# A change to a kernel

A Trainium2 kernel in Tile for eight cores. Each change is traced through the code before it is run; then its result is given, and at the end why.

## The inputs

From the reference program:

~~~python
kernel_name = 'mk_adj_ffn_d1_adj_r2_55d0ba'
~~~

The reference program's inputs, by name, type and shape, before any split over the cores:

~~~text
x: bfloat16 [4096, 256]
adj: bfloat16 [4096, 4096]
L0_gnn_W: bfloat16 [256, 256]
L0_gnn_b: bfloat16 [256]
L0_ffn_W_fc1: bfloat16 [512, 256]
L0_ffn_b_fc1: bfloat16 [512]
L0_ffn_W_in: bfloat16 [2048, 512]
L0_ffn_conv_w: bfloat16 [1024, 4]
L0_ffn_conv_b: bfloat16 [1024]
L0_ffn_W_xproj: bfloat16 [64, 1024]
L0_ffn_W_dt: bfloat16 [1024, 32]
L0_ffn_b_dt: bfloat16 [1024]
L0_ffn_A_log: bfloat16 [1024, 16]
L0_ffn_D: bfloat16 [1024]
L0_ffn_W_out: bfloat16 [512, 1024]
L0_ffn_W_fc2: bfloat16 [256, 512]
L0_ffn_b_fc2: bfloat16 [256]
~~~

## The kernel

This version passes the check below. Parts that the changes do not touch are left out, as marked.

~~~python
from concourse import mybir, bass
F32 = mybir.dt.float32
BF = mybir.dt.bfloat16
ALU = mybir.AluOpType
AF = mybir.ActivationFunctionType
ET = mybir.EngineType
# ... lines 7 to 13 stand in the diff
        "L0_ffn_conv_w": (AX, None),
        "L0_ffn_conv_b": (AX,),
        "L0_ffn_W_xproj": (None, AX),
        "L0_ffn_W_dt": (AX, None),
        "L0_ffn_b_dt": (AX,),
        "L0_ffn_A_log": (AX, None),
        "L0_ffn_D": (AX,),
    }
class Buf:
    def __init__(self, tag):
        self.tag, self.users, self.held = tag, [], False
class Node:
    def __init__(self, flex, opts, fn, deps, pos, acq, rel, dma, lat, grp):
        self.flex = flex
        self.opts, self.fn, self.deps, self.pos = opts, fn, deps, pos
        self.acq, self.rel, self.dma, self.lat, self.grp = acq, rel, dma, lat, grp
        self.start = self.end = self.done = None
        self.eng = None
class Sched:
# ... lines 33 to 35 left out
    def add(self, eng, cost, fn, deps=(), pos=0.0, acq=(), rel=(), dma=0, lat=0, grp=None, coll=False, behind=None, after=0):
        opts = eng if isinstance(eng, dict) else {eng: cost}
        n = Node(isinstance(eng, dict), opts, fn, [d for d in deps if d is not None], pos, list(acq), list(rel), dma, lat, grp)
        n.coll, n.behind, n.after = coll, behind, after
# ... lines 40 to 43 left out
    def run(self):
# ... lines 45 to 57 left out
        while pend:
# ... lines 59 to 115 left out
            if pend:
                if not events:
                    raise RuntimeError("no schedule: %s %s %s %s" % (used, lock, [(b.tag, [(u.fn.__code__.co_firstlineno, u.pos, u.done) for u in b.users]) for b in relq if b.tag == "m"], [(m.pos, m.fn.__code__.co_firstlineno, m.opts, [b.tag for b in m.acq]) for m in pend[:8]]))
# ... lines 119 to 121 left out
    def fits(self, n, used):
        need = {}
        for b in n.acq:
            need[b.tag] = need.get(b.tag, 0) + 1
        return not any(used[k] + v > self.caps[k] for k, v in need.items())
def kernel(tc, ins, outs):
# ... lines 128 to 130 left out
    Wg, bg = ins["L0_gnn_W"], ins["L0_gnn_b"]
    Wfc1, bfc1 = ins["L0_ffn_W_fc1"], ins["L0_ffn_b_fc1"]
    Win = ins["L0_ffn_W_in"]
    cw, cb_ = ins["L0_ffn_conv_w"], ins["L0_ffn_conv_b"]
    Wx, Wdt, bdt = ins["L0_ffn_W_xproj"], ins["L0_ffn_W_dt"], ins["L0_ffn_b_dt"]
# ... lines 136 to 142 stand in the diff
    add = sd.add
    with tc.sbuf_pool(name="sb", bufs=1) as sb, tc.psum_pool(name="ps", bufs=1) as ps, \
            tc.tile_pool(name="dr", bufs=1, space=bass.MemoryType.DRAM) as dr:
        def mt(shape, dt=F32, name="m"):
            return ps.tile(shape, dt, name=name, tag="m", bufs=CAP["m"])
        def wt(tag, shape, dt=BF, name=None):
            return sb.tile(shape, dt, name=name or tag, tag=tag, bufs=CAP[tag])
        def ct(name, shape, dt=F32):
            return sb.tile(shape, dt, name=name)
        idn = ct("idn", [128, 128], BF)
        nc.gpsimd.memset(idn[:], 0.0)
        nc.gpsimd.affine_select(out=idn[:], in_=idn[:], compare_op=ALU.not_equal, fill=1.0,
                                base=0, pattern=[[-1, 128]], channel_multiplier=1)
        ones = ct("ones", [128, 1], BF)
        nc.vector.memset(ones[:], 1.0)
        onesr = ct("onesr", [1, H], BF)
# ... lines 159 to 182 left out
        WxT = ct("WxT", [128, 64], BF)
        Wd = ct("Wd", [128, 128], BF)
        bdr = ct("bdr", [1, 128], BF)
        Aneg = ct("Aneg", [128, 16])
        Wo = ct("Wo", [128, 8, 256], BF)
        hl = ct("hl", [128, 16])
        mv = ct("mv", [128, NG, 2])
        lnv = ct("lnv", [128, NG])
        lrs = ct("lrs", [128, NG])
        lsum = ct("lsum", [128, NG])
        cwn = ct("cwn", [128, 4], BF)
        cbn = ct("cbn", [128, 1], BF)
        dpn = ct("dpn", [128, 1], BF)
        wxn = ct("wxn", [64, 128], BF)
        wdn = ct("wdn", [128, 32], BF)
        aln = ct("aln", [128, 16], BF)
        bf1 = ct("bf1", [128, 4], BF)
        cwf = ct("cwf", [128, 4])
# ... lines 201 to 209 stand in the diff
            def op():
                o = mk()
                st["o"] = o
                st["cm"] = tc.collective(replica_groups=RG, shared_outs=[o[part]], sems=1)
                st["cc"] = st["cm"].__enter__()
            def trig():
                cc, o = st["cc"], st["o"]
                (sem,) = cc.sems
                inc = cc.remote_dma_broadcast_einops(o[part], src()[part], remote_sem=sem, **kw)
                cc.wait_inc(sem, inc, acquire=[o[part]])
                st["cm"].__exit__(None, None, None)
                R[key] = o
                R["trig", key] = cc.last_trigger
            cb = Buf("c")
            a = add("G", 60, op, list(opn_deps), pos, acq=list(acq) + [cb], dma=1, lat=300, after=900)
            n = add("G", 60, trig, list(deps) + [a], pos, rel=list(rel) + [cb], dma=nbytes, lat=500, coll=True)
# ... lines 226 to 228 left out
        def load(q, fn, nbytes, pos, deps=(), acq=(), k=1):
            return add(q, 460 * k, fn, deps, pos, acq=acq, dma=nbytes, lat=1300)
        LD = []
        def qload(o, i):
            d = nc.sync.dma_start(out=o, in_=i)
            if len(LD) > 1:
                tc.add_manual_dep(d.ins, LD[-2].ins.name, mybir.DependencyInfo(
                    mybir.DependencyClass.Sync, mybir.DependencyReason.DATA), reason="short DMA queue")
            LD.append(d)
        def qadd(fn, deps, pos, nbytes, acq=(), rel=(), **kw):
            q = Buf("dq")
            return add("S", 460, fn, deps, pos, acq=list(acq) + [q], rel=list(rel) + [q], dma=nbytes, lat=1300, **kw)
# ... lines 241 to 250 left out
                def f(g=g, hh=hh):
                    t = R["an", g, hh] = wt("bc", [128, 2048], name="an")
                    nc.sync.dma_start(out=t[:], in_=rows(adj, g, slice(hh * 2048, hh * 2048 + 2048), pid))
# ... lines 254 to 256 left out
            def f(g=g):
                nc.sync.dma_start(out=xs[:, 8 * g:8 * g + 8, :],
                                  in_=x[1024 * g:1024 * g + 1024, :].rearrange("(p r) f -> p r f", r=8))
            ld_xs.append(load("S", f, 512 << 10, -97))
        stn = []
        for g in range(NG):
            def f(g=g):
                st = sb.tile([128, 6], F32, name="st", tag="st", bufs=2)
                nc.vector.bn_stats(st[:], xo[:, g, :])
                nc.vector.bn_aggr(mv[:, g, :], st[:])
# ... lines 267 to 271 left out
        for g in range(NG):
            for q in range(4):
                mb = Buf("m")
# ... lines 275 to 281 left out
                def f2(e, g=g, q=q):
# ... lines 283 to 292 left out
        def cp(e, o, i):
            if e == "A":
                nc.scalar.copy(o, i)
            else:
                ENG[e].tensor_copy(o, i)
        n1 = add("A", 220, lambda: nc.scalar.activation(lrs[:], R["rs"][:], AF.Ln, bias=onef[:]), rsn[-1:], -95, rel=[rsb])
        n_ds = add("A", 220, lambda: nc.scalar.activation(dself[:], lrs[:], AF.Exp, scale=-0.5), [n1], -94)
        n2 = add("V", 80, lambda: nc.vector.tensor_tensor(lsum[:], lnv[:], lrs[:], ALU.add), [n1, lnv_n], -95)
        n3 = add("A", 220, lambda: nc.scalar.activation(sc[:, :, 0], lsum[:], AF.Exp, scale=-0.5), [n2], -95)
        n4 = add("V", 80, lambda: nc.vector.scalar_tensor_tensor(sc[:, :, 1], mv[:, :, 0], -1.0, sc[:, :, 0],
                                                                 ALU.mult, ALU.mult), [n3], -95)
# ... lines 304 to 306 left out
        def wload(key, shape, mk, nbytes, deps, tag="bc", q=False):
# ... lines 308 to 320 left out
            def f():
                for o, i in pairs:
                    nc.sync.dma_start(out=o, in_=i)
            return load("S", f, nbytes, wpos, deps, k=len(pairs))
        l_wg = wload("wgn", [128, 2, 256], lambda t: [(t[:], Wg[:, :].rearrange("(a p) f -> p a f", p=128))], 131072, [n_sc])
        l_bg = cload([(bgb[:], bg[None, :].to_broadcast([128, 256]))], 65536, [n_sc])
# ... lines 327 to 331 left out
        l_s2 = cload([(wxn[:], Wx[:, :]), (wdn[:], Wdt[:, :]), (aln[:], Alog[:, :]), (bdr[:], bdt[None, :]),
# ... lines 333 to 335 left out
            def f(e, b=b):
                s0, s1 = scall[:, b % 8, b // 8, 0:1], scall[:, b % 8, b // 8, 1:2]
                if e == "A":
                    nc.scalar.activation(xs[:, b, :], xs[:, b, :], AF.Identity, bias=s1, scale=s0)
                else:
                    ENG[e].tensor_scalar(xs[:, b, :], xs[:, b, :], s0, s1, ALU.mult, ALU.add)
            xsn.append(add({"V": 260, "A": 493, "G": 540}, 0, f, [n_sc, ld_xs[b // 8]], -80 + .01 * b))
        xson = [add({"V": 260}, 0, lambda e, g=g: ENG[e].tensor_scalar(
            xso[:, g, :], xo[:, g, :], sc[:, g, 0:1], sc[:, g, 1:2], ALU.mult, ALU.add), [n4], -93 + g) for g in range(NG)]
        def pe_ev(mmcost, mm, evcosts, ev, deps, pos, rel=(), acq2=(), rel2=()):
            b = Buf("m")
            a = add("T", mmcost, mm, deps, pos, acq=[b], rel=rel)
            return add(evcosts, 0, ev, [a], pos, rel=[b] + list(rel2), acq=acq2)
        def f():
            tw = R["tw"] = mt([128, 2, 2, 128], BF, name="tw")
            for a in range(2):
                for k in range(2):
                    nc.tensor.transpose(tw[:, k, a, :], R["wgn"][:, a, k * 128:(k + 1) * 128], idn[:])
        n_wg = pe_ev(260, f, {"V": 330, "A": 600}, lambda e: cp(e, WgT[:].rearrange("p k (a o) -> p k a o", a=2), R["tw"][:]),
                     [l_wg], -78, rel=[nb["wgn"]])
        def f():
            tw = R["tw2"] = mt([128, 4, 2, 128], BF, name="tw2")
            for uz in range(2):
                for m in range(4):
                    nc.tensor.transpose(tw[:, m, uz, :], R["wu_n"][:, uz, m * 128:(m + 1) * 128], idn[:])
# ... lines 361 to 364 left out
        n_wi = pe_ev(560, f, {"V": 640, "A": 920}, evw, [l_wu], -77, rel=[nb["wu_n"]],
                     acq2=[wTb])
        def f():
            wps = R["wps"] = mt([128, 2, 256], F32, name="wps")
            for k in range(2):
                for m in range(4):
                    nc.tensor.matmul(wps[:, k, :], lhsT=R["fc1n"][:, m, k * 128:(k + 1) * 128],
                                     rhs=R["winT"][:, m, :, :].rearrange("p a b -> p (a b)"), start=(m == 0), stop=(m == 3))
        n_uz = pe_ev(1000, f, {"V": 600, "A": 600}, lambda e: cp(e, Wuz[:], R["wps"][:]), [n_wi, l_f1], -76, rel=[nb["fc1n"], wTb])
        def f():
            bps = R["bps"] = mt([128, 2], F32, name="bps")
            for uz in range(2):
                for m in range(4):
                    nc.tensor.matmul(bps[:, uz:uz + 1], lhsT=R["winT"][:, m, uz, :], rhs=bf1[:, m:m + 1],
                                     start=(m == 0), stop=(m == 3))
        n_buz = pe_ev(250, f, {"V": 100, "A": 220}, lambda e: cp(e, buz[:], R["bps"][:]), [n_wi, l_s1], -76, rel=[wTb])
        def f():
            nc.vector.tensor_copy(cwf[:], cwn[:])
            for k in range(4):
                nc.vector.tensor_scalar(dgw[:, k, :], idn[:], cwf[:, k:k + 1], None, ALU.mult)
            nc.vector.tensor_copy(cbt[:], cbn[:])
        n_cw = add("V", 800, f, [l_s1], -75)
        def f():
            nc.vector.tensor_copy(dpf[:], dpn[:])
            nc.vector.tensor_scalar(dgD[:], idn[:], dpf[:], None, ALU.mult)
        n_dp = add("V", 350, f, [l_s2], -74)
        def f():
            t3 = R["tw3"] = mt([128, 64], BF, name="tw3")
            nc.tensor.transpose(t3[:], wxn[:], idn[0:64, 0:64])
        n_wx = pe_ev(100, f, {"V": 150, "A": 300}, lambda e: cp(e, WxT[:], R["tw3"][:]), [l_s2], -74)
        def f():
            t4 = R["tw4"] = mt([32, 128], BF, name="tw4")
            nc.tensor.transpose(t4[:], wdn[:], idn[:])
        def f2(e):
            cp(e, Wd[0:32, :], R["tw4"][:])
            cp(e, Wd[64:96, :], R["tw4"][:])
        n_wd = pe_ev(100, f, {"V": 300}, f2, [l_s2], -73)
        n_ae = add("A", 220, lambda: nc.scalar.activation(aex[:], aln[:], AF.Exp), [l_s2], -73)
        n_an = add("V", 80, lambda: nc.vector.tensor_scalar(Aneg[:], aex[:], -1.0, None, ALU.mult), [n_ae], -73)
        f2b = Buf("bc")
        n_wo = []
        def outw(gate):
# ... lines 407 to 411 left out
            l_wo = [wload(("won", j), [128, 4, 512], lambda t, j=j: [(t[:], Wout[:, j * 512:(j + 1) * 512].rearrange(
                "(a p) c -> p a c", p=128))], 524288, [gate], q=True) for j in range(2)]
            def f():
                tw = R["tw5"] = mt([128, 4, 2, 128], BF, name="tw5")
                for a in range(2):
                    for m in range(4):
                        nc.tensor.transpose(tw[:, m, a, :], R["fc2n"][:, a, m * 128:(m + 1) * 128], idn[:])
            def ev2(e):
                R["f2T"] = wt("bc", [128, 4, 256], name="wld")
                cp(e, R["f2T"][:], R["tw5"][:].rearrange("p m a o -> p m (a o)"))
            n_f2 = pe_ev(560, f, {"A": 920}, ev2, [l_f2], 0.2, rel=[nb["fc2n"]], acq2=[f2b])
            for cpr in range(4):
                def f(cpr=cpr):
                    wop = R["wop", cpr] = mt([128, 2, 256], F32, name="wop")
                    for j in range(2):
                        for m in range(4):
                            cl = (cpr % 2) * 256 + j * 128
                            nc.tensor.matmul(wop[:, j, :], lhsT=R["won", cpr // 2][:, m, cl:cl + 128],
                                             rhs=R["f2T"][:, m, :], start=(m == 0), stop=(m == 3))
                n_wo.append(pe_ev(1000, f, {"A": 600},
# ... lines 432 to 448 stand in the diff
                for k in range(2):
                    def f(k=k, q=q):
                        if k == 0 and q == 0:
                            R["gs", c] = ps.tile([128, 2, RW], F32, name="gs", tag="g", bufs=1)
                        gs = R["gs", c]
                        for jb in range(q * 8, q * 8 + 8):
                            nc.tensor.matmul(gs[:, k, :], lhsT=xs[:, jb, k * 128:(k + 1) * 128],
                                             rhs=adjT[:, gr, jb, sl], start=(jb == 0 and k == 0), stop=False,
                                             skip_group_check=True)
                        if q == 3:
                            nc.tensor.matmul(gs[:, k, :], lhsT=xso[sl, gr, k * 128:(k + 1) * 128], rhs=idn[sl, sl],
                                             start=False, stop=True, skip_group_check=True)
                    prev = add("T", 500, f, [prev] + xsn[q * 8:q * 8 + 8] + ([xson[gr]] if q == 3 else []) +
                               [evac[gr, q]], p0 + .0001 * (k + 2 * q), acq=[gb] if k == 0 and q == 0 else [])
            p = p0 + .001
            gstb, mb = Buf("gst"), Buf("m")
            def f():
                R["gst", c] = wt("gst", [128, 2, RW])
                nc.scalar.copy(R["gst", c][:], R["gs", c][:])
            n = add("A", 270, f, [prev], p, acq=[gstb], rel=[gb])
            def f():
                xp = R["xp", c] = mt([128, 256], F32, name="xp")
                for k in range(2):
# ... lines 472 to 491 stand in the diff
                nc.scalar.activation(rstd[sl], rstd[sl], AF.Exp, scale=-0.5)
            n5 = add("A", 450, f, [n], p)
            xnb, mb2, xtb = Buf("xn"), Buf("m"), Buf("xt")
            def f():
                xn = R["xn", c] = wt("xn", [128, 256])
                nc.vector.tensor_scalar(xn[sl], R["x1", c][sl], R["m2", c][sl, 0:1], R["rstd", c][sl], ALU.subtract, ALU.mult)
            n = add("V", 320, f, [n5], p, acq=[xnb], rel=[x1buf])
            def f():
                xtp = R["xtp", c] = mt([128, 2, RW], BF, name="xtp")
                for k in range(2):
                    nc.tensor.transpose(xtp[:, k, :], R["xn", c][sl, k * 128:(k + 1) * 128], idn[sl, sl])
            n = add("T", 150, f, [n], p, acq=[mb2], rel=[xnb])
            def f():
                R["xt", c] = wt("xt", [128, 2, RW])
                nc.scalar.copy(R["xt", c][:], R["xtp", c][:])
            n = n_xt = add("A", 270, f, [n], p, acq=[xtb], rel=[mb2])
            evb = Buf("ev")
            nev = N["ev", c] = coll(("ev", c), lambda: wt("ev", [128, 8, 2, RW]), lambda: R["xt", c], [n], [n5], p,
                                    4096 * RW, acq=[evb], rel=[xtb], repeat="R p k t -> S p R k t")
            urb = B["ur", c] = Buf("ur")
            def f():
                ur = R["ur", c] = wt("ur", [128, 3 + T])
# ... lines 514 to 521 stand in the diff
            for h in range(nh_):
                mb = Buf("m")
                def f(h=h):
                    uu = R["uu", c, h] = mt([128, H], F32, name="uu")
                    for k in range(2):
                        nc.tensor.matmul(uu[:].rearrange("p (i r) -> p i r", r=8), lhsT=Wuz[:, k, 0:128],
                                         rhs=evh(h, k), start=(k == 0), stop=(k == 1))
                n = add("T", 500, f, [nev, n_uz], p, acq=[mb], rel=[evb])
                def f(h=h):
                    nc.scalar.activation(R["ur", c][:, 3 + h * H:3 + (h + 1) * H], R["uu", c, h][:], AF.Identity,
                                         bias=buz[:, 0:1])
                N["uu", c, h] = N["uul", c] = add("A", 580, f, [n, nh, n_buz], p, rel=[mb])
            usb, zsb, Pb = Buf("us"), Buf("zs"), Buf("P")
            B["us", c], B["zs", c] = usb, zsb
            g = ("silu", c)
            cvb = {}
            for h in range(nh_):
                cvb[h] = Buf("m")
                def f(h=h):
                    cv = R["cv", c, h] = mt([128, H], F32, name="cv")
                    for k in range(4):
                        nc.tensor.matmul(cv[:], lhsT=dgw[:, k, :], rhs=R["ur", c][:, h * H + k:h * H + k + H],
                                         start=(k == 0), stop=(k == 3))
                N["cv", c, h] = add("T", 960, f, [N["uu", c, i] for i in range(h + 1)] + [n_cw], p, acq=[cvb[h]], rel=[urb])
            def f():
                R["us", c], R["zs", c] = wt("us", [128, T]), wt("zs", [128, 8, RW])
                nc.scalar.preload_act_table_set("silu_and_others")
            nsw = add("A", 1290, f, [n_xt if c == 0 else N["uu", c, nh_ - 1]], p, grp=None if c == 0 else g,
                      acq=[usb, zsb])
            usn, zsn = [], []
            for h in range(nh_):
                def f(h=h):
                    nc.scalar.activation(R["us", c][:, h * H:(h + 1) * H], R["cv", c, h][:], AF.Silu, bias=cbt[:])
                usn.append(add("A", 580, f, [N["cv", c, h], nsw], p, rel=[cvb[h]], grp=g))
            N["us", c] = usn
            for h in range(nh_):
                mb = Buf("m")
                def f(h=h):
                    zz = R["zz", c, h] = mt([128, H], F32, name="zz")
                    for k in range(2):
                        nc.tensor.matmul(zz[:].rearrange("p (i r) -> p i r", r=8), lhsT=Wuz[:, k, 128:256],
                                         rhs=evh(h, k), start=(k == 0), stop=(k == 1))
                nz = add("T", 500, f, [nev, N["cv", c, nh_ - 1]], p + .0005 * (h + 1), acq=[mb], rel=[evb])
                def f(h=h):
# ... lines 566 to 605 stand in the diff
            hs = slice(64 * h, 64 * h + 64)
            us = slice(off, off + H)
            B["dl", ui], dub, dTb = Buf("dl"), Buf("du"), Buf("duT")
            B["duT", ui] = dTb
            mb, eb = Buf("m"), Buf("e")
            def f():
# ... lines 612 to 618 stand in the diff
            def f2():
                e = R["e", ui]
                nc.scalar.activation(e[:], e[:], AF.Exp, bias=c40[:], scale=-1.0)
            def f3():
                e = R["e", ui]
                nc.scalar.activation(e[:], e[:], AF.Ln, bias=onef[:])
            n = add("A", 571, f1, [n], p, acq=[eb])
            n = add("A", 613, f2, [n], p)
            n = add("A", 613, f3, [n], p)
            def f():
                R["dl", ui] = wt("dl", [128, H], F32)
                nc.vector.tensor_tensor(R["dl", ui][:], R["vp", ui][:], R["e", ui][:], ALU.max)
            n = N["dl", ui] = add("V", 610, f, [n], p, rel=[mb, eb], acq=[B["dl", ui]])
            def f(e):
                R["du", ui] = wt("du", [128, H])
                ENG[e].tensor_tensor(R["du", ui][:], R["dl", ui][:], R["us", c][:, us], ALU.mult)
            n = N["du", ui] = add({"V": 610} if ui == 0 else {"G": 1120}, 0, f, [n, N["us", c][h]], p,
                                  rel=[B["us", c], B["dl", ui]], acq=[dub])
            if ui == 0:
                B["du", 0] = dub
                N["duT", 0], N["dgl", 0] = n, []
                return
            def f():
                t = R["dTp", ui] = mt([128, 4, 128], BF, name="dTp")
                for m in range(4):
                    nc.tensor.transpose(t[:, m, :], R["du", ui][:, 128 * m:128 * m + 128], idn[:])
            def f2(e):
                R["duT", ui] = wt("duT", [128, 4, 128])
                cp(e, R["duT", ui][:], R["dTp", ui][:])
            N["duT", ui] = pe_ev(300, f, {"A": 480}, f2, [n], p, rel=[dub], acq2=[dTb])
            BTb, dgb = Buf("BT"), Buf("dg")
            B["dg", ui] = dgb
            def f():
                t = R["BTp", ui] = mt([128, 4, 64], BF, name="BTp")
                for m in range(4):
                    nc.tensor.transpose(t[:, m, :], R["S", c][hs, 128 * m:128 * m + 128], idn[hs, hs])
# ... lines 655 to 679 stand in the diff
            def load_c(g):
                b = B["Ct", ui, g] = Buf("bc")
                def f():
                    t = R["Ct", ui, g] = wt("bc", [128, 4, T], name="Ct")
                    qload(t[:], R["bcd", c][None, 16 + 4 * g:20 + 4 * g, off:off + T].to_broadcast([128, 4, T]))
                N["Ct", ui, g] = qadd(f, [N["bcd", c, off // H],
                                                   N.get(("scan", ui + (4 * g - 5) // 16, (4 * g - 5) % 16))],
                                     p0 + (4 * g - 5) * dp, 1024 * T, acq=[b])
            for s in range(16):
# ... lines 689 to 691 left out
                ab, bb, hb, pb = Buf("at"), Buf("b"), Buf("ht"), Buf("pt")
                def f(s=s):
                    at = R["at", ui, s] = wt("at", [128, T], F32)
                    nc.scalar.activation(at[:], R["dl", ui][:], AF.Exp, scale=Aneg[:, s:s + 1])
                na = add("A", 615, f, [N["dl", ui], n_an], p0 + (s - 2) * dp, behind=N.get("exp"), acq=[ab],
                         rel=[B["dl", ui]])
                N["exp"] = na
                if ui == 0:
                    if j == 0:
# ... lines 701 to 707 stand in the diff
                    def fb(e, s=s, g=g, j=j):
                        b = R["b", ui, s] = wt("bt", [128, T])
                        ENG[e].tensor_tensor(b[:], R["du", 0][:], R["Bt", g][:, j, :], ALU.mult)
# ... lines 711 to 718 stand in the diff
                else:
                    nb_ = add("T", 280, f, [N["duT", ui]] + N["dgl", ui], p0 + (s - 1) * dp, behind=N.get("mul"),
                              acq=[bb], rel=[B["duT", ui], B["dg", ui]])
                N["mul"] = nb_
                def f(s=s):
                    ht = R["ht", ui, s] = wt("ht", [128, T])
                    init = 0.0 if ui == 0 else hl[:, s:s + 1]
                    nc.vector.tensor_tensor_scan(ht[:], R["at", ui, s][:], R["b", ui, s][:], init, ALU.mult, ALU.add)
                ns = add("V", 1120 if ui == 0 else 1180, f, [na, nb_, N.get(("hl", ui - 1, s))], p0 + s * dp,
                         behind=N.get("scan"), acq=[hb], rel=[ab, bb])
                N["scan", ui, s] = N["scan"] = ns
                if not final:
                    def f(s=s):
                        nc.scalar.copy(hl[:, s:s + 1], R["ht", ui, s][:, T - 1:T])
                    N["hl", ui, s] = add("A", 190, f, [ns], p0 + (s + 1) * dp, rel=[hb])
                def f(e, s=s, g=g, j=j):
                    pt = R["pt", ui, s] = wt("pt", [128, T])
                    ENG[e].tensor_tensor(pt[:], R["ht", ui, s][:], R["Ct", ui, g][:, j, :], ALU.mult)
                vc = {"V": 338}
                nm = add(vc if final and s > 13 else {**vc, "G": 1107}, 0, f, [ns, N["Ct", ui, g]],
                         p0 + (s + 1) * dp, acq=[pb], rel=[hb, B["Ct", ui, g]])
                def f(s=s):
                    if s == 0:
                        R["y", ui] = ps.tile([128, T], F32, name="y", tag="y", bufs=2)
                    nc.tensor.matmul(R["y", ui][:], lhsT=idn[:], rhs=R["pt", ui, s][:], start=(s == 0), stop=False)
                N["dbg", ui, s] = [na, nb_, ns, nm] + ([N["hl", ui, s]] if not final else [])
                ny = add("T", 240, f, [nm] + N.get(("y", ui), [])[:1], p0 + (s + 1.5) * dp, acq=[yb] if s == 0 else [], rel=[pb])
                N["y", ui] = N.get(("y", ui), []) + [ny]
            def f():
# ... lines 748 to 760 stand in the diff
            if not final:
                ysb = Buf("ys")
                def f():
                    R["ys", ui] = wt("ys", [128, 8, 64])
                    nc.scalar.copy(R["ys", ui][:], yv())
                n = add("A", 190 + 850 * k, f, [n], -11 + c, rel=[yb], acq=[ysb])
# ... lines 767 to 781 stand in the diff
                     acq=[yrb], rel=[B["yg", og]], rearrange="R p S t -> S p R t")
            mb, obb, oab = Buf("m"), Buf("ob"), Buf("bc")
            def f():
                op = R["op", og] = mt([128, 256], F32, name="op")
                for r in range(8):
                    nc.tensor.matmul(op[sl], lhsT=R["yr", og][:, r, :], rhs=Wo[:, r, :], start=(r == 0), stop=False)
                nc.tensor.matmul(op[sl], lhsT=onesr[:, 0:RW], rhs=bf2r[:], start=False, stop=True)
# ... lines 789 to 814 stand in the diff
        for k,v in N.items():
            if isinstance(v,Node): v=[v]
            if k[0] in ('x1','ev','uu','us','S','bcd','dl','du','yg','open','yr','oa','G','P'): print('PP', k, [(int(n.start/100)/10, int(n.done/100)/10) for n in v])
        for ui in range(len(U)):
            print('PP scan', ui, [int(N['scan',ui,s].start/100)/10 for s in range(16)])
# ... lines 820 to 822 left out
        for n in order:
            if n.eng=='V':
                if n.start-pv>400: print('PP Vgap at %.1f len %.1f line %d pos %.3f'%(n.start/1000,(n.start-pv)/1000,n.fn.__code__.co_firstlineno,n.pos))
# ... lines 826 to 832 left out
~~~

## The check

Each version is built for the chip and then run in the instruction-level simulator with its race detector on. The run must end, and the outputs must be finite and agree with the reference within bounds. A version can fail by a data race, a semaphore race, a deadlock, NaN or inf, wrong values, a read of memory that it has not written, or a refusal by the build. The simulator fills memory that was never written with NaN and refuses most reads of bytes that still belong to an earlier tile. Tile gives a tile its slot at its first write; tiles of one tag take their slots in the order in which the code first writes them, while other ready work may be reordered; a deadlock over slots is found when the kernel is built.

## Change 1, to the kernel above

~~~diff
--- before.py
+++ after.py
@@ -7,7 +7,8 @@
 AX = ("core_a", "core_b", "hbm")
 RG = [list(range(8))]
 NG = 4
-SPLIT = (0, 3)
+HALVES = (0,)
+OUTS = (1, 1, 1, 2)
 H = 512
 def input_shard_spec():
     return {
@@ -136,7 +137,7 @@
     Alog, Dp = ins["L0_ffn_A_log"], ins["L0_ffn_D"]
     Wout, Wfc2, bfc2 = ins["L0_ffn_W_out"], ins["L0_ffn_W_fc2"], ins["L0_ffn_b_fc2"]
     ENG = {"V": nc.vector, "G": nc.gpsimd}
-    CAP = {"m": 3, "g": 1, "y": 2, "b": 2, "bc": 6, "at": 6, "ht": 5, "pt": 4, "bt": 2, "dl": 2, "du": 2, "duT": 2, "BT": 2, "dg": 2,
+    CAP = {"m": 3, "g": 1, "y": 2, "b": 2, "bc": 9, "at": 6, "ht": 5, "pt": 4, "bt": 2, "dl": 2, "du": 2, "duT": 2, "BT": 2, "dg": 2,
            "ur": 2, "us": 3, "zs": 3, "ev": 2, "G": 1, "P": 1, "S": 2, "e": 1, "x1": 4, "gst": 1, "gt": 1, "xn": 1, "xt": 1,
            "yg": 2, "ys": 1, "yr": 1, "ob": 1, "c": 1, "dq": 2}
     sd = Sched(CAP)
@@ -201,9 +202,9 @@
         dpf = ct("dpf", [128, 1])
         aex = ct("aex", [128, 16])
         nc.vector.memset(Wd[:], 0.0)
-        dgt = [ct(f"dgt{k}", [128, 4, 128, 16], BF) for k in range(2)]
+        dgt = [ct(f"dgt{k}", [128, 4, 64, 16], BF) for k in range(2)]
         nc.gpsimd.memset(dgt[0][:, 0], 0.0)
-        dgd = dr.tile([128, 4, 128, 16], BF, name="dgd")
+        dgd = dr.tile([128, 4, 64, 16], BF, name="dgd")
         R, N = {}, {}
         def coll(key, mk, src, deps, opn_deps, pos, nbytes, acq=(), rel=(), part=slice(0, 128), **kw):
             st = {}
@@ -432,17 +433,8 @@
                                   lambda e, cpr=cpr: cp(e, Wo[:, cpr * 2:cpr * 2 + 2, :], R["wop", cpr][:]),
                                   [n_f2, l_wo[cpr // 2]], 0.2 + cpr * .05, rel=[nb["won", cpr // 2], f2b]))
         B = {}
-        OG = {}
-        CH = []
-        for g in range(NG):
-            for k in range(2 if g in SPLIT else 1):
-                OG[len(CH)] = ("og", g, k if g + 1 == NG else 0)
-                CH.append((g, 64 * k, 64 if g in SPLIT else 128))
         def prep(c, p0, gate=None):
-            gr, pr, RW = CH[c]
-            T = 8 * RW
-            nh_ = T // H
-            sl = slice(pr, pr + RW)
+            gr, pr, RW, T, nh_, sl = c, 0, 128, 1024, 2, slice(0, 128)
             gb = Buf("g")
             prev = gate
             for q in range(4):
@@ -472,20 +464,17 @@
                     nc.tensor.matmul(xp[sl, :], lhsT=R["gst", c][:, k, :], rhs=WgT[:, k, :], start=(k == 0), stop=(k == 1))
             n = add("T", 260, f, [n, n_wg], p, acq=[mb], rel=[gstb])
             gtb, x1buf = Buf("gt"), Buf("x1")
-            og, ogf = OG[c], OG[c] not in B
-            x1buf = B[og] = B.get(og) or Buf("x1")
+            x1buf = B["x1", c] = Buf("x1")
             def f():
                 t = wt("gt", [128, 256], F32)
                 nc.vector.scalar_tensor_tensor(t[sl], R["xp", c][sl, :], dself[sl, gr:gr + 1], bgb[sl], ALU.mult, ALU.add)
-                if ogf:
-                    R["x1", og] = wt("x1", [128, 256], F32)
-                x1 = R["x1", c] = R["x1", og]
+                x1 = R["x1", c] = wt("x1", [128, 256], F32)
                 nc.vector.scalar_tensor_tensor(x1[sl], t[sl], 0.0, xo[sl, gr, :], ALU.max, ALU.add)
                 st = sb.tile([128, 6], F32, name="st2", tag="st", bufs=2)
                 nc.vector.bn_stats(st[sl], x1[sl])
                 m2 = R["m2", c] = sb.tile([128, 2], F32, name="m2", bufs=2)
                 nc.vector.bn_aggr(m2[sl], st[sl])
-            n = N["x1", c] = add("V", 1400, f, [n, n_ds, l_bg], p, acq=[gtb] + ([x1buf] if ogf else []), rel=[mb, gtb])
+            n = N["x1", c] = add("V", 1400, f, [n, n_ds, l_bg], p, acq=[gtb, x1buf], rel=[mb, gtb])
             def f():
                 rstd = R["rstd", c] = sb.tile([128, 1], F32, name="rstd", bufs=2)
                 nc.scalar.activation(rstd[sl], R["m2", c][sl, 1:2], AF.Ln, bias=epst[sl])
@@ -514,8 +503,7 @@
                 if c == 0:
                     nc.gpsimd.memset(ur[:, 0:3], 0.0)
                 else:
-                    pT = 8 * CH[c - 1][2]
-                    nc.gpsimd.tensor_copy(ur[:, 0:3], R["ur", c - 1][:, pT:pT + 3])
+                    nc.gpsimd.tensor_copy(ur[:, 0:3], R["ur", c - 1][:, T:T + 3])
             nh = add("G", 130, f, [N.get(("uul", c - 1))], p, acq=[urb], rel=[B["ur", c - 1]] if c else [])
             def evh(h, k):
                 return R["ev", c][:, :, k, 64 * h:64 * h + 64].rearrange("p r i -> p i r")
@@ -566,40 +554,57 @@
                     nc.scalar.activation(R["zs", c][:, :, 64 * h:64 * h + 64].rearrange("p r i -> p i r"),
                                          R["zz", c, h][:].rearrange("p (i r) -> p i r", r=8), AF.Silu, bias=buz[:, 1:2])
                 zsn.append(add("A", 580, f, [nz, nsw], p + .0005, rel=[mb], grp=g))
-            mb = Buf("m")
-            KP = 64 * nh_
-            def f():
-                xp = R["xpj", c] = mt([128, H], F32, name="xpj")
-                for h in range(nh_):
-                    nc.tensor.matmul(xp[64 * h:64 * h + 64, :], lhsT=WxT[:], rhs=R["us", c][:, h * H:(h + 1) * H],
-                                     start=True, stop=True)
-            n = add("T", 240 * nh_, f, usn + [n_wx], p, acq=[mb], rel=[usb])
-            def f(e):
-                R["P", c] = wt("P", [128, H])
-                cp(e, R["P", c][0:KP], R["xpj", c][0:KP])
-            n = add({"V": 600} if c < 1 else {"A": 580}, 0, f, [n], p, acq=[Pb], rel=[mb], grp=None if c < 1 else g)
-            add("A", 1290, lambda: nc.scalar.preload_act_table_set("natural_log_exp_and_others"), usn + zsn + [n], p, grp=g)
-            Gb = Buf("G")
-            nG = coll(("G", c), lambda: wt("G", [128, 8, H]), lambda: R["P", c], [n], [usn[0]], p, 524288 * nh_,
-                      acq=[Gb], rel=[Pb], part=slice(0, KP), repeat="R p t -> S p R t")
-            mb, Sb = Buf("m"), Buf("S")
+            nx = 2 if c in HALVES else 1
+            KP = 128 // nx
+            Gb, Sb = Buf("G"), Buf("S")
             B["S", c] = Sb
-            def f():
-                sp = R["sp", c] = mt([128, H], F32, name="sp")
-                for r in range(8):
-                    nc.tensor.matmul(sp[0:KP], lhsT=idn[0:KP, 0:KP], rhs=R["G", c][0:KP, r, :], start=(r == 0), stop=(r == 7))
-            n = add("T", 2600, f, [nG], p, acq=[mb], rel=[Gb])
-            def f():
-                R["S", c] = wt("S", [128, H])
-                nc.scalar.copy(R["S", c][0:KP], R["sp", c][0:KP])
-            N["S", c] = n = add("A", 580, f, [n], p, acq=[Sb], rel=[mb])
-            for h in range(nh_):
-                def f(h=h):
-                    if h == 0:
-                        R["bcd", c] = dr.tile([32, T], BF, name=f"bcd{c}")
-                    r0 = 0 if c == 0 else 16
-                    nc.sync.dma_start(out=R["bcd", c][r0:32, h * H:(h + 1) * H], in_=R["S", c][64 * h + 32 + r0:64 * h + 64, :])
-                N["bcd", c, h] = add("S", 460, f, [n], p, rel=[Sb], dma=16384, lat=1300)
+            nP = []
+            for q in range(nx):
+                mb, hh = Buf("m"), range(q * 2 // nx, (q + 1) * 2 // nx)
+                qs = slice(KP * q, KP * q + KP)
+                def f(q=q, hh=hh):
+                    xp = R["xpj", c, q] = mt([128, H], F32, name="xpj")
+                    for h in hh:
+                        nc.tensor.matmul(xp[64 * h:64 * h + 64, :], lhsT=WxT[:], rhs=R["us", c][:, h * H:(h + 1) * H],
+                                         start=True, stop=True)
+                n = add("T", 240 * len(hh), f, [usn[h] for h in hh] + [n_wx], p + q * .0001, acq=[mb], rel=[usb])
+                def f(e, q=q, qs=qs):
+                    if q == 0:
+                        R["P", c] = wt("P", [128, H])
+                    cp(e, R["P", c][qs], R["xpj", c, q][qs])
+                nP.append(add({"V": 600} if c < 1 else {"A": 580}, 0, f, [n] + nP, p + q * .0001, acq=[Pb] if q == 0 else [],
+                              rel=[mb], grp=None if c < 1 else g))
+            add("A", 1290, lambda: nc.scalar.preload_act_table_set("natural_log_exp_and_others"),
+                usn + zsn + ([] if c < 1 else nP), p, grp=g)
+            N["S", c] = []
+            for q in range(nx):
+                qs = slice(KP * q, KP * q + KP)
+                def mkG(q=q):
+                    if q == 0:
+                        R["Gt", c] = wt("G", [128, 8, H])
+                    return R["Gt", c]
+                nG = coll(("G", c, q), mkG, lambda: R["P", c], [nP[q]], [usn[0]] if q == 0 else [N["G", c, q - 1]], p + q * .0001,
+                          524288 * 2 // nx, acq=[Gb] if q == 0 else [], rel=[Pb], part=qs, repeat="R p t -> S p R t")
+                mb = Buf("m")
+                def f(q=q, qs=qs):
+                    sp = R["sp", c, q] = mt([128, H], F32, name="sp")
+                    for r in range(8):
+                        nc.tensor.matmul(sp[qs], lhsT=idn[qs, qs], rhs=R["Gt", c][qs, r, :], start=(r == 0), stop=(r == 7))
+                n = add("T", 2600, f, [nG], p + q * .0001, acq=[mb], rel=[Gb])
+                def f(q=q, qs=qs):
+                    if q == 0:
+                        R["S", c] = wt("S", [128, H])
+                    nc.scalar.copy(R["S", c][qs], R["sp", c, q][qs])
+                n = add("A", 580, f, [n], p + q * .0001, acq=[Sb] if q == 0 else [], rel=[mb])
+                for h in range(q * 2 // nx, (q + 1) * 2 // nx):
+                    N["S", c].append(n)
+                    def f(h=h):
+                        if h == 0:
+                            R["bcd", c] = dr.tile([32, T], BF, name=f"bcd{c}")
+                        r0 = 16 if c or h else 0
+                        nc.sync.dma_start(out=R["bcd", c][r0:32, h * H:(h + 1) * H],
+                                          in_=R["S", c][64 * h + 32 + r0:64 * h + 64, :])
+                    N["bcd", c, h] = add("S", 460, f, [n], p, rel=[Sb], dma=16384, lat=1300)
         def delta(ui, p):
             c, off = U[ui]
             h = off // H
@@ -612,7 +617,7 @@
                 vp = R["vp", ui] = mt([128, H], F32, name="vp")
                 nc.tensor.matmul(vp[:], lhsT=Wd[hs, :], rhs=R["S", c][hs, :], start=True, stop=False)
                 nc.tensor.matmul(vp[:], lhsT=bdr[:], rhs=onesr[:], start=False, stop=True)
-            n = add("T", 500, f, [N["S", c], n_wd], p, acq=[mb], rel=[B["S", c]])
+            n = add("T", 500, f, [N["S", c][h], n_wd], p, acq=[mb], rel=[B["S", c]])
             def f1():
                 e = R["e", ui] = wt("e", [128, H], F32)
                 nc.scalar.activation(e[:], R["vp", ui][:], AF.Relu, bias=c40[:], scale=-1.0)
@@ -655,25 +660,27 @@
             def f2(e):
                 R["BT", ui] = wt("BT", [128, 4, 16])
                 cp(e, R["BT", ui][:], R["BTp", ui][:, :, 32:48])
-            n = pe_ev(240, f, {"A": 250}, f2, [N["S", c]], p, rel=[B["S", c]],
+            n = pe_ev(240, f, {"A": 250}, f2, [N["S", c][h]], p, rel=[B["S", c]],
                       acq2=[BTb])
-            def f():
-                t = dgd[:]
-                st = [x[0] for x in t.ap]
-                nc.sync.dma_start(out=bass.AP(t.tensor, t.offset, [[st[0] + st[2], 128], [st[1], 4], [1, 16]]),
-                                  in_=R["BT", ui][:])
-            n = add("S", 460, f, [n] + N["zf"] + N.get("dgl", []), p, dma=524288, lat=1300, rel=[BTb])
+            wd = []
+            for k in range(2):
+                def f(k=k):
+                    t = dgd[:]
+                    st = [x[0] for x in t.ap]
+                    nc.sync.dma_start(out=bass.AP(t.tensor, t.offset + 64 * k * st[0],
+                                                  [[st[0] + st[2], 64], [st[1], 4], [1, 16]]),
+                                      in_=R["BT", ui][64 * k:64 * k + 64])
+                wd.append(add("S", 460, f, [n] + N["zf"] + N.get("dgl", []), p, dma=262144, lat=1300, rel=[BTb]))
             N["dgl"] = []
-            for m in range(4):
+            for m in range(2):
                 def f(m=m):
-                    qload(dgt[ui % 2][:, m], dgd[:, m])
-                N["dgl"].append(qadd(f, [n, N.get(("scan", ui - 1, 2 * m - 1))], p, 524288,
+                    qload(dgt[ui % 2][:, 2 * m:2 * m + 2], dgd[:, 2 * m:2 * m + 2])
+                N["dgl"].append(qadd(f, wd + [N.get(("scan", ui - 1, 2 * m - 1))], p, 524288,
                                     acq=[dgb] if m == 0 else [], behind=N["dgl"][-1] if m else None))
             N["dgl", ui] = N["dgl"]
         def scan(ui, p0, dp):
             c, off = U[ui]
             T = H
-            RW = CH[c][2]
             k = 0.5
             yb = Buf("y")
             final = ui + 1 == len(U)
@@ -701,7 +708,7 @@
                         btb = B["Bt", g] = Buf("bc")
                         def f(g=g):
                             t = R["Bt", g] = wt("bc", [128, 4, T], name="Bt")
-                            qload(t[:], R["bcd", c][None, 4 * g:4 * g + 4, :].to_broadcast([128, 4, T]))
+                            qload(t[:], R["bcd", c][None, 4 * g:4 * g + 4, 0:T].to_broadcast([128, 4, T]))
                         N["Bt", g] = qadd(f, [N["bcd", c, 0], N.get(("scan", 0, 4 * g - 5))],
                                          p0 + (4 * g - 6) * dp, 1024 * T, acq=[btb])
                     bb = Buf("bt")
@@ -711,8 +718,10 @@
                 def f(s=s):
                     b = R["b", ui, s] = ps.tile([128, T], F32, name="b", tag="b", bufs=2)
                     for m in range(4):
-                        nc.tensor.matmul(b[:, 128 * m:128 * m + 128], lhsT=R["duT", ui][:, m, :],
-                                         rhs=dgt[ui % 2][:, m, :, s], start=True, stop=True)
+                        for k in range(2):
+                            ks, o = slice(64 * k, 64 * k + 64), 128 * m + 64 * k
+                            nc.tensor.matmul(b[:, o:o + 64], lhsT=R["duT", ui][ks, m, :],
+                                             rhs=dgt[ui % 2][ks, m, :, s], start=True, stop=True)
                 if ui == 0:
                     nb_ = add({"V": 338, "G": 1107}, 0, fb, [N["du", 0], N["Bt", g]], p0 + (s - 1) * dp, behind=N.get("mul"),
                               acq=[bb], rel=[B["du", 0], B["Bt", g]])
@@ -748,13 +757,13 @@
                 nc.tensor.matmul(R["y", ui][:], lhsT=dgD[:], rhs=R["us", c][:, off:off + H], start=False, stop=True)
             n = add("T", 240, f, N["y", ui] + [n_dp], -11 + c, rel=[B["us", c]])
             n_fin = n
-            og, oc, o0 = OG[c], [i for i in range(len(CH)) if OG[i] == OG[c]], pos[c] - int(pos[c])
-            first = c == oc[0] and off == 0
+            op = c, off // H if OUTS[c] == 2 else 0
+            first = off == 0 or OUTS[c] == 2
             if first:
-                B["yg", og] = Buf("yg")
-            RO = RW * len(oc)
+                B["yg", op] = Buf("yg")
+            RO = 128 // OUTS[c]
             i0, i1 = off // 8, (off + T) // 8
-            w0 = i0 + (RW if c != oc[0] else 0)
+            w0 = i0 % RO
             w1 = w0 + i1 - i0
             yv = lambda: R["y", ui][:].rearrange("p (i r) -> p r i", r=8)
             src = yv
@@ -767,15 +776,14 @@
                 src = lambda: R["ys", ui][:]
             def f(e):
                 if first:
-                    R["yg", og] = wt("yg", [128, 8, RO])
-                ENG[e].tensor_tensor(R["yg", og][:, :, w0:w1], src(), R["zs", c][:, :, i0:i1], ALU.mult)
+                    R["yg", op] = wt("yg", [128, 8, RO])
+                ENG[e].tensor_tensor(R["yg", op][:, :, w0:w1], src(), R["zs", c][:, :, i0:i1], ALU.mult)
             N["yg", ui] = add({"V": 60 + 1080 * k} if final else {"V": 70 + 535 * k, "G": 140 + 1933 * k}, 0, f, [n],
-                              -11 + c, rel=[yb if final else ysb, B["zs", c]], acq=[B["yg", og]] if first else [])
-            if c == oc[-1] and off + T == 8 * RW:
-                outp(og, RO, CH[oc[0]], -10 + c, [N["yg", i] for i in range(len(U)) if U[i][0] in oc], n_fin,
-                     [N["x1", i] for i in oc])
-        def outp(og, RW, ch, p, deps, early, x1n):
-            gr, pr, _ = ch
+                              -11 + c, rel=[yb if final else ysb, B["zs", c]], acq=[B["yg", op]] if first else [])
+            if OUTS[c] == 2 or off:
+                outp(op, RO, -10 + c, [N["yg", i] for i in range(len(U)) if U[i][0] == c and (OUTS[c] == 1 or i == ui)], n_fin)
+        def outp(og, RW, p, deps, early):
+            gr, pr = og[0], RW * og[1]
             sl = slice(pr, pr + RW)
             yrb = Buf("yr")
             n = coll(("yr", og), lambda: wt("yr", [128, 8, RW]), lambda: R["yg", og], deps, [early], p, 2048 * RW,
@@ -789,26 +797,24 @@
             n_op = add("T", 1100, f, [n] + n_wo, p, acq=[mb], rel=[yrb])
             def f():
                 R["ob", og] = wt("ob", [128, 256])
-                nc.vector.tensor_tensor(R["ob", og][sl], R["op", og][sl], R["x1", og][sl], ALU.add)
-            n2 = add("V", 340, f, [n_op, *x1n], p, acq=[obb], rel=[mb, B[og]])
+                nc.vector.tensor_tensor(R["ob", og][sl], R["op", og][sl], R["x1", gr][sl], ALU.add)
+            n2 = add("V", 340, f, [n_op], p, acq=[obb], rel=[mb, B["x1", gr]])
             n3 = coll(("oa", og), lambda: wt("bc", [128, 8, 256], name="oa"), lambda: R["ob", og], [n2], [n], p, 4096 * RW,
                       acq=[oab], rel=[obb], part=sl, repeat="R p f -> S p R f")
             t0 = 1024 * gr + (512 if pr else 0)
             def f():
                 nc.sync.dma_start(out=out[t0:t0 + 8 * RW, :].rearrange("(p r) f -> p r f", r=8), in_=R["oa", og][sl])
             add("S", 460, f, [n3], p, dma=4096 * RW, lat=1300, rel=[oab])
-        U = [(c, off) for c, ch in enumerate(CH) for off in range(0, 8 * ch[2], H)]
+        U = [(c, off) for c in range(NG) for off in (0, H)]
         prep(0, -60)
-        N["zf"] = [qadd(lambda m=m: qload(dgd[:, m], dgt[0][:, 0]), [N["G", 0]], -30 + m, 524288) for m in range(4)]
-        outw(N["S", 0])
+        N["zf"] = [qadd(lambda m=m: qload(dgd[:, 2 * m:2 * m + 2], dgt[0][:, 0:1].to_broadcast([128, 2, 64, 16])), [l_s2],
+                        -30 + m, 524288) for m in range(2)]
+        outw(N["S", 0][1])
         delta(0, -40)
-        pos = [(1024 * g + 8 * p) / 1024 for g, p, _ in CH]
-        AHEAD = {0: [1, 2], 2: [3], 3: [4, 5]}
         for ui, (c, off) in enumerate(U):
-            if off == 0:
-                for c2 in AHEAD.get(c, ()):
-                    prep(c2, -20 + c2, gate=N["us", c2 - 1][0] if c2 > 1 else N["ev", 0])
-            scan(ui, pos[c] + off / 1024, 1 / 32)
+            if off == 0 and c + 1 < NG:
+                prep(c + 1, -19 + c, gate=N["us", c][0])
+            scan(ui, c + off / 1024, 1 / 32)
             if ui + 1 < len(U):
                 delta(ui + 1, -19.5 + U[ui + 1][0])
         order = sd.run(); print('PRED',sd.total)
~~~

### Trace

1. Hunks in order.
 - `SPLIT` becomes `HALVES = (0,)` and `OUTS = (1, 1, 1, 2)`.
 - `CAP["bc"]` goes from 6 to 9.
 - `dgt` and `dgd` become `[128, 4, 64, 16]`.
 - `prep` is fixed at `RW, T, nh_ = 128, 1024, 2`; `x1` is one tile per chunk; the `ur` tail copy uses `T`.
 - Projection, exchange and sum for chunk 0 run in two partition halves: `xpj`, `P`, `Gt`, `sp`, `S`, `bcd`.
 - `delta` takes `N["S", c][h]`; the diagonal is written by two DMAs and read back by two.
 - `scan` reads `0:T` of `bcd`; the `b` matmul is split into two 64-row pieces.
 - `yg`, `outp`, `zf`, `U` and the main loop are re-keyed.

2. Space. Each `dgt` falls from 4*128*16*2 = 16384 to 8192 bytes per partition, so two save 16384. Three more `bc` slots of 4096 bytes (`[128, 2048]` BF) cost 12288. The net is 4096 bytes less. PSUM tags m 3, g 1, y 2, b 2 still make 8 banks.

3. Projection in halves. For c = 0, `nx` = 2 and `KP` = 64. Trip q = 0 has `hh = range(0, 1)` and writes `xp[0:64]`; q = 1 has `range(1, 2)` and writes `xp[64:128]`. The copy reads `R["xpj", c, q][qs]`, exactly those rows, and the second copy depends on `[n] + nP`, so `R["P", c]` exists first. For c = 1 to 3, `nx` = 1 and both h run into one tile. No row is read unwritten.

4. Exchange. `mkG` creates `R["Gt", c]` at q = 0 and returns the same tile at q = 1; `part=qs` bounds each collective to its rows. Is `N["G", c, q - 1]` defined? The setter is in the omitted tail of `coll` (lines 226 to 228); the earlier `[N["G", 0]]` in `zf`, with no printed assignment, shows that `coll` registers its key. The summing matmul uses `idn[qs, qs]` with `Gt[qs]`, output `sp[qs]`: at q = 1, rows 64:128 against the lower identity block. The two halves use separate `m` tiles and write rows 0:64 and 64:128, so no bank quadrant is shared by those two row positions.

5. `bcd`. For c = 0, h = 0, `r0` = 0 and rows 0:32 of columns 0:512 are written. For h = 1, `r0` = 16. `Bt` reads rows 0..15 in `0:T` with T = 512, inside the h = 0 write, and depends on `N["bcd", c, 0]`. `Ct` reads rows 16..31 at `off:off + T`, covered for both h. This closes.

6. Diagonal in DRAM. The strides are st0 = 4*64*16 = 4096, st1 = 1024, st2 = 16. For k = 1 the start is row 64 and each step is 4096 + 16: element i lands at row 64 + i, column i. For k = 0 it is row i, column i. The last trip reaches row 127, column 63, inside the tensor. `zf` zeroes m = 0, 1 and then 2, 3 by broadcasting `dgt[0][:, 0:1]`, `[128, 1, 64, 16]`, whose bytes the opening memset writes. The diagonal writes wait on `N["zf"]` and the prior `dgl`; the read-backs wait on both `wd`. Values are right.

7. The `b` matmul. The new lines are
 `ks, o = slice(64 * k, 64 * k + 64), 128 * m + 64 * k`
 `nc.tensor.matmul(b[:, o:o + 64], lhsT=R["duT", ui][ks, m, :], rhs=dgt[ui % 2][ks, m, :, s], start=True, stop=True)`.
 Numerically, m = 0, k = 0 contracts rows 0..63 with a 64-wide diagonal into columns 0:64; k = 1 contracts rows 64..127 into 64:128; the last, m = 3, k = 1, fills 448:512. All 512 columns are written, each once, and a clear of bits by `start=True` does no harm because nothing accumulates. The sums are right.

8. Which part of the array and which bank do these use? Each has K = 64: k = 0 starts at partition 0, k = 1 at partition 64. Those are different row tiles of the same tiling mode, each with 128 output partitions, so all four quadrants. `b` is `[128, T]` F32 with T = 512, exactly one 2 KiB bank. Eight instructions alternate row tile 0, 64, 0, 64 into that bank. Is anything between them? They are in one loop on one engine, write disjoint columns, and carry no wait. The Trainium skill's PSUM page says that different row tiles are not able to access one PSUM bank at the same time and that software must synchronise them; measured, such writes into one bank and quadrant raise the collision error at four or more fp32 columns. Here there are 64 columns each.

9. Does queue order close it? The Trainium skill's TensorE page describes matmuls in distinct row groups running concurrently, starting about 4 ns apart, while completing in program order. Completion order does not keep the two output streams apart. Tile gives two TensorE instructions queue order only, which does not cover two row tiles in one bank. Before the change K was 128 at every m, so there was a single row tile. The suspicion stands, from ui = 1 onward, on every s.

10. `vp` as a comparison: `Wd[hs, :]` with K = 64 and then `bdr[:]` with K = 1 share a bank, but these differ in tile height, so they are not two positions of one mode. The measured case is two positions of one mode, as in step 8.

11. Output path. `RO` = 128 for c < 3: `i0` = 0 and 64 give columns 0:64 and 64:128. For c = 3, `RO` = 64 and `i0 % RO` = 0 in both trips, with separate tiles. `t0` = 3072 and 3584, rows `sl` 0:64 and 64:128. `R["x1", gr]` is set under key c = gr. The dropped `*x1n` wait follows through `ev`, `us` and `S`. `N["S", c]` as a list passes the printing loop.

12. Loop order. Chunk c + 1 is prepared at off = 0 of chunk c, so delta(2), called at ui = 1, finds `N["S", 1]`. The internals of `run` are left out, so slot scheduling cannot be fully traced; nothing printed shows a cycle.

13. Weighing. Values, shapes and space hold. The one fault is the pair of row tiles writing one `b` bank with no order between them, present in every scan after the first. The forecast is a PSUM bank conflict, reported as a race; the remaining doubt is whether the checker models row-tile concurrency.

Verdict before the run: it fails with a data race (chance of passing: 30 in 100).

### Result

The version failed with a data race.

~~~text
concourse.bass_interp.WorkerRaceCondition: Worker process crashed during simulation: 1 (exit code 1), 2 (exit code 1), 3 (exit code 1), 4 (exit code 1), 5 (exit code 1), 7 (exit code 1), 8 (exit code 1)
Worker 1 raised bass_rust.PsumBankConflict: PSUM bank conflict (core 0): PE WRITE(b_1291) and the earlier PE WRITE(b_1291) both use PSUM bank 6, partitions 0-31, and nothing orders them: the earlier instruction is PE instruction #1244 and engine PE is only synchronized with PE instructions through #1204. PSUM collision: two Tensor Engine matmuls from different row tiles (stationary operands at SBUF partitions 0 and 64, tiling mode 64x128) write the same PSUM bank quadrant (partitions 0-127 and 0-127) without ordering. The PE array runs different row tiles of one tiling mode concurrently; on tr [cut]
Prior Instruction I-1292 :  PE Matmult wait:S[DMAHW3_88]>=96 out=[dt.float32@b_1291_set:[[512, 128], [1, 64]]] in=[dt.bfloat16@dgt1_158_set:[[4096, 64], [16, 64]], dt.bfloat16@duT_979_set:[[512, 64], [1, 128]]] start_tensor_calc=True stop_tensor_calc=True tile_size=(64, 128) tile_position=(0, 0) ldweights=False  layer=timed_kernel
Current Instruction I-1293 :  PE Matmult out=[dt.float32@b_1291_set+64:[[512, 128], [1, 64]]] in=[dt.bfloat16@dgt1_158_set+262144:[[4096, 64], [16, 64]], dt.bfloat16@duT_979_set+32768:[[512, 64], [1, 128]]] start_tensor_calc=True stop_tensor_calc=True tile_size=(64, 128) tile_position=(64, 0) ldweights=False  layer=timed_kernel
Prior Instruction Traceback:
File "kernel.py", line 838, in kernel
n.fn()
File "kernel.py", line 723, in f
nc.tensor.matmul(b[:, o:o + 64], lhsT=R["duT", ui][ks, m, :],
~~~

## Trying a fix

Steps 8 and 9 found it: I-1292 and I-1293 are k = 0 and k = 1 of one `b` tile, stationary partitions 0 and 64, in bank 6; the text is cut after "on tr". Full-height operands with zeroed opposite halves keep one row tile and 64-wide diagonals.

~~~diff
--- before.py
+++ after.py
@@ -205,4 +205,7 @@
         dgt = [ct(f"dgt{k}", [128, 4, 64, 16], BF) for k in range(2)]
         nc.gpsimd.memset(dgt[0][:, 0], 0.0)
+        duz = [ct(f"duz{k}", [128, 4, 2, 128], BF) for k in range(2)]
+        for k in range(2):
+            nc.vector.memset(duz[k][:], 0.0)
         dgd = dr.tile([128, 4, 64, 16], BF, name="dgd")
         R, N = {}, {}
@@ -649,7 +652,9 @@
                     nc.tensor.transpose(t[:, m, :], R["du", ui][:, 128 * m:128 * m + 128], idn[:])
             def f2(e):
-                R["duT", ui] = wt("duT", [128, 4, 128])
-                cp(e, R["duT", ui][:], R["dTp", ui][:])
-            N["duT", ui] = pe_ev(300, f, {"A": 480}, f2, [n], p, rel=[dub], acq2=[dTb])
+                R["duT", ui] = duz[ui % 2]
+                for k in range(2):
+                    ks = slice(64 * k, 64 * k + 64)
+                    cp(e, R["duT", ui][ks, :, k, :], R["dTp", ui][ks])
+            N["duT", ui] = pe_ev(300, f, {"A": 960}, f2, [n], p, rel=[dub], acq2=[dTb])
             BTb, dgb = Buf("BT"), Buf("dg")
             B["dg", ui] = dgb
@@ -720,7 +725,7 @@
                     for m in range(4):
                         for k in range(2):
-                            ks, o = slice(64 * k, 64 * k + 64), 128 * m + 64 * k
-                            nc.tensor.matmul(b[:, o:o + 64], lhsT=R["duT", ui][ks, m, :],
-                                             rhs=dgt[ui % 2][ks, m, :, s], start=True, stop=True)
+                            o = 128 * m + 64 * k
+                            nc.tensor.matmul(b[:, o:o + 64], lhsT=R["duT", ui][:, m, k, :],
+                                             rhs=dgt[ui % 2][:, m, :, s], start=True, stop=True)
                 if ui == 0:
                     nb_ = add({"V": 338, "G": 1107}, 0, fb, [N["du", 0], N["Bt", g]], p0 + (s - 1) * dp, behind=N.get("mul"),
~~~

Every `b` matmul now contracts 128 rows from partition 0, so no second row tile exists; zero halves add exact zeros because `dgt` is finite. Two `duz` tiles take 4096 bytes per partition and replace two `duT` slots of 1024, so 2048 of the 4096 bytes saved are used and the total stays below the original. The remaining risk is a later fault in the output path or in slot scheduling, which the first error hid. Chance of passing: 80 in 100.

The patched version passed the check.

The run confirms that the patched version builds and that the detector finds nothing more; it was not run on a chip. The patch cures the fault without an added wait: every `b` matmul contracts 128 rows from partition 0. It keeps the 64-wide diagonals, and gives up the 64-row contraction and 2048 of the 4096 bytes saved per partition. The output path passed with it, and was not tested alone. The first error could not have hidden a deadlock over slots, since that is found when the kernel is built and the failing version had been built.

## Why change 1 failed

The rule that decides the case stands on the Trainium skill's PSUM page: different row tiles of one tiling mode may not write one bank and quadrant at the same time, and software has to order them. What protected these lines before the change was the full 128-row contraction.

A chip would be harmed: the page measured error 1004 for such writes at four or more fp32 columns, and these have 64.

The trace in hindsight. Steps 7 to 9 decided it and hold: eight matmuls per `b` tile with queue order alone. Recounted and right: 16384 bytes saved against 12288 added, strides 4096, 1024 and 16, last columns 448:512. Step 4 inferred from left-out lines that `coll` registers its key; the build got past that lookup, which settles it. Step 12's doubt over slot scheduling is settled for the building of both versions, and the patched version ran to its end. Step 13's doubt whether the checker models row tiles is settled: it does. Step 10's `vp` pair also stands in the starting kernel and in the patched version, and both passed.

To carry over. When matmuls of one tiling mode take their stationary operands from different row tiles, such as pieces of a 128-row contraction at partitions 0 and 64, check whether they write the same PSUM bank and quadrants; disjoint columns and queue order do not order two row tiles.
